# Banded attention matmuls regrouped from 128-key tiles to 64-key blocks, with narrower query windows

A Trainium2 kernel in raw Bass for eight cores, reviewed for correctness before it was run.

## The reference

~~~python
import numpy as np
import jax
import jax.numpy as jnp
def _softmax(x, axis=-1):
    return jax.nn.softmax(x, axis=axis)
def _gelu(x):
    return jax.nn.gelu(x, approximate=True)
def _silu(x):
    return jax.nn.silu(x)
def _sigmoid(x):
    return jax.nn.sigmoid(x)
def _layernorm(x, axis=-1, eps=1e-5):
    m = jnp.mean(x, axis=axis, keepdims=True)
    v = jnp.var(x, axis=axis, keepdims=True)
    return (x - m) / jnp.sqrt(v + eps)
def _scatter_add(tgt, idx, src, axis=0):
    return tgt.at[idx].add(src)
def _segment_sum(src, seg, n):
    return jax.ops.segment_sum(src, seg, n)
kernel_name = 'mk_prb_d1_jaxref_1024_ac2e21'
def setup_inputs(seed: int = 0):
    np.random.seed(seed)
    _w = jnp.asarray
    def _L0_attn_setup():
        import math
        import jax, jax.numpy as jnp
        import numpy as np
        NUM_HEADS = 8
        ATTN_STD = np.array([1.0, 2.0, 4.0, 8.0, 1.0, 2.0, 4.0, 8.0], dtype=np.float32)
        ATTN_OFFSET = np.array([-1.0, -2.0, -4.0, -8.0, -1.0, -2.0, -4.0, -8.0], dtype=np.float32)
        def _gaussian_attn_weights(qlen, dtype):
            stds = jnp.asarray(ATTN_STD, dtype=dtype)[:, None, None]
            offs = jnp.asarray(ATTN_OFFSET, dtype=dtype)[:, None, None]
            q = jnp.arange(qlen, dtype=dtype)[None, :, None]
            k = jnp.arange(qlen, dtype=dtype)[None, None, :]
            dist = k - q - offs
            inv_norm = 1.0 / (stds * math.sqrt(2.0 * math.pi))
            return inv_norm * jnp.exp(-0.5 * (dist / stds) ** 2)
        key = jax.random.key(seed)
        k1, k2, k3 = jax.random.split(key, 3)
        B, L, D = (2, 2048, 1024)
        values = jax.random.normal(k1, (B, L, D), dtype=jnp.float32)
        input_weights = 0.02 * jax.random.normal(k2, (D, D), dtype=jnp.float32)
        output_weight = 0.02 * jax.random.normal(k3, (D, D), dtype=jnp.float32)
        return {'values': values, 'input_weights': input_weights, 'output_weight': output_weight}
    _L0_attn_in = _L0_attn_setup()
    def _L0_ffn_setup():
        import jax, jax.numpy as jnp
        import numpy as np
        B, S, D = (4, 2048, 1024)
        N_EXPERTS, EXPERT_SIZE = (16, 256)
        WIDTH = N_EXPERTS * EXPERT_SIZE
        key = jax.random.key(seed)
        k_x, k_w1, k_w2, k_g = jax.random.split(key, 4)
        x = jax.random.normal(k_x, (B, S, D), dtype=jnp.float32)
        w1 = jax.random.normal(k_w1, (D, WIDTH), dtype=jnp.float32) / np.sqrt(D).astype(np.float32)
        b1 = jnp.zeros((WIDTH,), dtype=jnp.float32)
        w2 = jax.random.normal(k_w2, (WIDTH, D), dtype=jnp.float32) / np.sqrt(WIDTH).astype(np.float32)
        b2 = jnp.zeros((D,), dtype=jnp.float32)
        return {'x': x, 'w1': w1, 'b1': b1, 'w2': w2, 'b2': b2}
    _L0_ffn_in = _L0_ffn_setup()
    _d = {
        "L0_attn_values": _L0_attn_in["values"],
        "L0_attn_input_weights": _L0_attn_in["input_weights"],
        "L0_attn_output_weight": _L0_attn_in["output_weight"],
        "L0_ffn_w1": _L0_ffn_in["w1"],
        "L0_ffn_b1": _L0_ffn_in["b1"],
        "L0_ffn_w2": _L0_ffn_in["w2"],
        "L0_ffn_b2": _L0_ffn_in["b2"],
    }
    _x0 = _d["L0_attn_values"]
    _d["L0_attn_values"] = jax.random.normal(jax.random.fold_in(jax.random.key(seed), 1), (4, 4096, 1024), dtype=_x0.dtype)
    del _x0
    return _d
def reference(L0_attn_values, L0_attn_input_weights, L0_attn_output_weight, L0_ffn_w1, L0_ffn_b1, L0_ffn_w2, L0_ffn_b2):
    def _L0_attn_ref(values, input_weights, output_weight):
        import math
        import jax, jax.numpy as jnp
        import numpy as np
        NUM_HEADS = 8
        ATTN_STD = np.array([1.0, 2.0, 4.0, 8.0, 1.0, 2.0, 4.0, 8.0], dtype=np.float32)
        ATTN_OFFSET = np.array([-1.0, -2.0, -4.0, -8.0, -1.0, -2.0, -4.0, -8.0], dtype=np.float32)
        def _gaussian_attn_weights(qlen, dtype):
            stds = jnp.asarray(ATTN_STD, dtype=dtype)[:, None, None]
            offs = jnp.asarray(ATTN_OFFSET, dtype=dtype)[:, None, None]
            q = jnp.arange(qlen, dtype=dtype)[None, :, None]
            k = jnp.arange(qlen, dtype=dtype)[None, None, :]
            dist = k - q - offs
            inv_norm = 1.0 / (stds * math.sqrt(2.0 * math.pi))
            return inv_norm * jnp.exp(-0.5 * (dist / stds) ** 2)
        B, L, D = values.shape
        H = NUM_HEADS
        pd = D // H
        v = values @ input_weights.T
        v = v.reshape(B, L, H, pd).transpose(0, 2, 1, 3)
        probs = _gaussian_attn_weights(L, values.dtype)
        attended = jnp.einsum('hqk,bhkd->bhqd', probs, v)
        attended = attended.transpose(0, 2, 1, 3).reshape(B, L, D)
        return attended @ output_weight.T
    def _L0_ffn_ref(x, w1, b1, w2, b2):
        import jax, jax.numpy as jnp
        import numpy as np
        B, S, D = (4, 2048, 1024)
        N_EXPERTS, EXPERT_SIZE = (16, 256)
        WIDTH = N_EXPERTS * EXPERT_SIZE
        h = jax.nn.relu(jnp.einsum('bsd,dw->bsw', x, w1) + b1)
        return jnp.einsum('bsw,wd->bsd', h, w2) + b2
    x = L0_attn_values
    xn = _layernorm(x, axis=-1)
    x = x + _L0_attn_ref(xn, L0_attn_input_weights, L0_attn_output_weight) + _L0_ffn_ref(xn, L0_ffn_w1, L0_ffn_b1, L0_ffn_w2, L0_ffn_b2)
    return x
~~~

## The kernel before

This version passed the check below.

~~~python
import math
import numpy as np
import concourse.bass as bass
import concourse.mybir as mybir
from concourse.bass_utils import run_bass_kernel_spmd
F32 = mybir.dt.float32
BF16 = mybir.dt.bfloat16
AF = mybir.ActivationFunctionType
ALU = mybir.AluOpType
B, S, D, WID, NH = 4, 4096, 1024, 4096, 8
EPS = 1e-5
OWN = 2048
NT = 17
TOK = NT * 128
NO = 16
STD = [1.0, 2.0, 4.0, 8.0]
OFF = [-1.0, -2.0, -4.0, -8.0]
REACH = [16, 30, 62, 124]
PCOL = [128 + 2 * r for r in REACH]
POFF = [sum(PCOL[:k]) for k in range(4)]
GW = PCOL[3]
BASE = 16512
ACC_AT = 0
XN_AT = ACC_AT + 16 * 4096
WIN_AT = XN_AT + 8 * TOK * 2
V_AT = WIN_AT + 16384
ATT_AT = V_AT + NT * 2048
WOUT_AT = ATT_AT + 32768
MISC_AT = WOUT_AT + 16384
NPIECE = 4
PW = WID // NPIECE
PB = PW // 128
VORDER = [(0, 0, 256), (1, 0, 256), (0, 256, 256), (1, 256, 256), (2, 0, 256), (2, 256, 256),
          (0, 512, 256), (1, 512, 256), (2, 512, 256), (3, 0, 256), (3, 256, 256), (3, 512, 256),
          (0, 768, 256), (1, 768, 256), (2, 768, 256), (3, 768, 256)]
XT = 9
NP = 5
NSLOT = 6
VORDER += [(t, gq * 512, 512) for t in range(4, NT) for gq in range(2)]
NF2 = 32 * NPIECE + 1
def out_group(g2):
    if g2 >= NF2 - 2:
        return NO - 1, 512 + 256 * (g2 - (NF2 - 2)), 256
    o, gq = divmod(g2 % 32, 2)
    return o, gq * 512, 512
ROOT_BEHIND = {16: 7, 17: 8, 19: 9, 20: 10, 21: 11, 22: 12, 23: 13, 25: 14, 26: 15, 27: 16}
def groups_of(t):
    return max(i for i, g in enumerate(VORDER) if g[0] <= t) + 1
def build_nc():
    nc = bass.Bass("TRN2", target_bir_lowering=False)
    xp = nc.dram_tensor("xp", [TOK, D], F32, kind="ExternalInput").ap()
    w1 = nc.dram_tensor("w1", [D, WID], F32, kind="ExternalInput").ap()
    w2 = nc.dram_tensor("w2", [WID, D], F32, kind="ExternalInput").ap()
    wint = nc.dram_tensor("wint", [4, 2, 128, 1024], F32, kind="ExternalInput").ap()
    woutt = nc.dram_tensor("woutt", [D, D], F32, kind="ExternalInput").ap()
    small = nc.dram_tensor("small", [128, 36], F32, kind="ExternalInput").ap()
    b2t = nc.dram_tensor("b2t", [128, D], F32, kind="ExternalInput").ap()
    out = nc.dram_tensor("out", [OWN, D], F32, kind="ExternalOutput").ap()
    def at(name, cols, dt, off):
        return nc.alloc_sbuf_tensor_at(name, [128, cols], dt, offset=BASE + off).ap()
    acc = [at(f"acc{i}", 1024, F32, ACC_AT + i * 4096) for i in range(NO)]
    xn = at("xn", 8 * TOK, BF16, XN_AT)
    win_sb = at("win_sb", 8192, BF16, WIN_AT)
    vt = at("vt", NT * 1024, BF16, V_AT)
    att = at("att", 8 * OWN, BF16, ATT_AT)
    wout_sb = at("wout_sb", 8192, BF16, WOUT_AT)
    xntm = [at(f"xntm{i}", 1024, BF16, ATT_AT + (0, 2048, 4096, 6144, 28672, 30720)[i]) for i in range(NSLOT)]
    g0 = at("g0", GW, F32, ATT_AT + 8192)
    psq = [at(f"psq{k}", PCOL[k], F32, ATT_AT + 12288 + k * 1536) for k in range(4)]
    xh = at("xh", 1024, F32, ATT_AT + 24576)
    w1p = [at(f"w1p{i}", 8 * PW, BF16, (WIN_AT, V_AT + 16384)[i]) for i in range(2)]
    w2p = [at(f"w2p{i}", PB * 1024, BF16, (V_AT, ATT_AT + 16384)[i]) for i in range(2)]
    hid = [at(f"hid{i}", PB * 512, BF16, ATT_AT + i * 8192) for i in range(2)]
    b2_sb = at("b2_sb", 1024, F32, MISC_AT)
    prob = at("prob", sum(PCOL), BF16, MISC_AT + 4096)
    id_sb = at("id_sb", 128, BF16, MISC_AT + 6144)
    small_sb = at("small_sb", 36, F32, MISC_AT + 6400)
    one_sb = at("one_sb", 1, F32, MISC_AT + 7680)
    eps_sb = at("eps_sb", 1, F32, MISC_AT + 7744)
    lninv = at("lninv", 4, F32, MISC_AT + 7776)
    pre_sb = at("pre_sb", 1, F32, MISC_AT + 7712)
    st6 = [at(f"st6{i}", 12, F32, MISC_AT + 6592 + i * 64) for i in range(2)]
    mv = at("mv", 2 * NT, F32, MISC_AT + 6720)
    ve = at("ve", NT, F32, MISC_AT + 6880)
    rs = at("rs", NT, F32, MISC_AT + 6976)
    nw = at("nw", NT, F32, MISC_AT + 7072)
    i0 = at("i0", 128, F32, MISC_AT + 7168)
    def xin(t):
        return acc[t] if t < NO else xh
    pb = [nc.alloc_psum_tensor(f"pb{i}", [128, 512], F32).ap() for i in range(8)]
    ptr = [pb[6 + i].bitcast(BF16) for i in range(2)]
    sem = nc.alloc_semaphore
    s_x = [sem(f"s_x{i}") for i in range(NT)]
    s_i0, s_id, s_one, s_small, s_b2 = sem("s_i0"), sem("s_id"), sem("s_one"), sem("s_small"), sem("s_b2")
    s_win = [sem(f"s_win{i}") for i in range(4)]
    s_wout = sem("s_wout")
    s_w1 = [sem(f"s_w1{i}") for i in range(2)]
    s_w2 = [sem(f"s_w2{i}") for i in range(2)]
    s_iota, s_prob, s_step = sem("s_iota"), sem("s_prob"), sem("s_step")
    s_var, s_r0, s_root, s_xn = sem("s_var"), sem("s_r0"), sem("s_root"), sem("s_xn")
    s_xt, s_xfm = sem("s_xt"), sem("s_xfm")
    s_xd = [sem(f"s_xd{t}") for t in range(XT, NT)]
    s_vmm, s_vev = sem("s_vmm"), sem("s_vev")
    s_amm, s_ata, s_atd = sem("s_amm"), sem("s_ata"), sem("s_atd")
    s_omm, s_xb, s_y = sem("s_omm"), sem("s_xb"), sem("s_y")
    s_f1, s_relu, s_f2, s_fin = sem("s_f1"), sem("s_relu"), sem("s_f2"), sem("s_fin")
    s_o = sem("s_o")
    with nc.Block() as block:
        @block.sync
        def _(sync):
            sync.dma_start(xin(0)[:, :], xp[0:128, :]).then_inc(s_x[0], 16)
            sync.wait_ge(s_x[6], 16)
            sync.dma_start(small_sb[:, :], small[:, :]).then_inc(s_small, 16)
            sync.wait_ge(s_x[NT - 1], 16)
            for t in range(XT, NT):
                sync.wait_ge(s_xn, t + 1)
                sync.dma_start_transpose(
                    xn.rearrange("p (c n) -> p c n", c=8)[:, :, t * 128:(t + 1) * 128],
                    xntm[t % NSLOT][:, :]).then_inc(s_xd[t - XT], 16)
            sync.wait_ge(s_wout, 16)
            sync.dma_start(b2_sb[:, :], b2t[:, :]).then_inc(s_b2, 16)
            for g2 in range(32 * (NPIECE - 1), NF2):
                o, col, n = out_group(g2)
                sync.wait_ge(s_fin, g2 + 1)
                sync.dma_start(out[o * 128:(o + 1) * 128, col:col + n],
                               acc[o][:, col:col + n]).then_inc(s_o, 16)
            sync.wait_ge(s_o, 16 * (NF2 - 32 * (NPIECE - 1)))
            sync.nop()
        @block.gpsimd
        def _(g):
            def load_x(t):
                g.dma_start(xin(t)[:, :], xp[t * 128:(t + 1) * 128, :]).then_inc(s_x[t], 16)
            def load_win(q):
                g.dma_start(win_sb.rearrange("p (q h n) -> p q h n", q=4, h=2)[:, q, :, :],
                            wint[q].rearrange("h p n -> p h n")).then_inc(s_win[q], 16)
            load_x(1)
            load_win(0)
            g.iota(i0[:, :], pattern=[[-1, 128]], base=0, channel_multiplier=1,
                   allow_small_or_imprecise_dtypes=True).then_inc(s_i0, 1)
            load_x(2)
            load_win(1)
            load_x(3)
            load_win(2)
            load_x(4)
            load_win(3)
            for t in range(5, NT):
                load_x(t)
            g.iota(g0[:, :], pattern=[[-1, GW]], base=REACH[3], channel_multiplier=1,
                   allow_small_or_imprecise_dtypes=True).then_inc(s_iota, 1)
            def root(t):
                r, q, ve1 = rs[:, t:t + 1], nw[:, t:t + 1], ve[:, t:t + 1]
                g.wait_ge(s_r0, t + 1)
                done = 4 * (t - NP)
                g.tensor_scalar(ve1, mv[:, 2 * t + 1:2 * t + 2], float(np.float32(EPS)), None,
                                op0=ALU.add).then_inc(s_step, 1)
                g.tensor_tensor(q, r, r, op=ALU.mult).then_inc(s_step, 1)
                g.wait_ge(s_step, done + 2)
                g.tensor_tensor(q, q, ve1, op=ALU.mult).then_inc(s_step, 1)
                g.wait_ge(s_step, done + 3)
                g.tensor_scalar(q, q, -0.5, 1.5, op0=ALU.mult, op1=ALU.add).then_inc(s_step, 1)
                g.wait_ge(s_step, done + 4)
                g.tensor_tensor(r, r, q, op=ALU.mult).then_inc(s_root, 1)
            for t in range(NP, NT):
                root(t)
            g.wait_ge(s_xd[NT - 1 - XT], 16)
            g.dma_start(wout_sb.rearrange("p (c n) -> p c n", c=8),
                        woutt.rearrange("(c p) n -> p c n", p=128)).then_inc(s_wout, 16)
            def load_w1(p):
                g.dma_start(
                    w1p[p % 2].rearrange("p (c n) -> p c n", c=8),
                    w1.rearrange("(c p) n -> p c n", p=128)[:, :, p * PW:(p + 1) * PW]
                ).then_inc(s_w1[p % 2], 16)
            def load_w2(p):
                g.dma_start(
                    w2p[p % 2].rearrange("p (c n) -> p c n", c=PB),
                    w2.rearrange("(c p) n -> p c n", p=128)[:, p * PB:(p + 1) * PB, :]
                ).then_inc(s_w2[p % 2], 16)
            g.wait_ge(s_amm, 24)
            load_w1(0)
            g.wait_ge(s_amm, 32)
            load_w2(0)
            g.wait_ge(s_b2, 16)
            for o in range(NO):
                g.wait_ge(s_y, 2 * (o + 1))
                g.tensor_tensor(acc[o][:, :], acc[o][:, :], b2_sb[:, :], op=ALU.add).then_inc(s_xb, 1)
            g.wait_ge(s_omm, 32)
            load_w1(1)
            load_w2(1)
            for p in range(2, NPIECE):
                g.wait_ge(s_f1, 4 * PB * (p - 1))
                load_w1(p)
                g.wait_ge(s_f2, 32 * (p - 1))
                load_w2(p)
        @block.tensor
        def _(pe):
            def transposes(t):
                pe.wait_ge(s_xn, t + 1)
                if t >= 2:
                    pe.wait_ge(s_xfm, t - 1)
                for dc in range(8):
                    mm = pe.transpose(ptr[t % 2][:, dc * 128:(dc + 1) * 128],
                                      xntm[t % NSLOT][:, dc * 128:(dc + 1) * 128], id_sb[:, :])
                mm.then_inc(s_xt, 1)
            def values(i):
                t, col, n = VORDER[i]
                q, nq = col // 256, n // 256
                if t < XT:
                    pe.wait_ge(s_xfm, t + 1)
                else:
                    pe.wait_ge(s_xd[t - XT], 16)
                if t == 0:
                    pe.wait_ge(s_win[q], 16)
                if i >= 4:
                    pe.wait_ge(s_vev, i - 3)
                for dc in range(8):
                    mm = pe.matmul(
                        pb[i % 4][:, 0:n],
                        xn[:, dc * TOK + t * 128:dc * TOK + (t + 1) * 128],
                        win_sb.rearrange("p (q c n) -> p q c n", q=4, c=8)[:, q:q + nq, dc, :],
                        start=(dc == 0), stop=(dc == 7))
                mm.then_inc(s_vmm, 1)
            def attend(c):
                pe.wait_ge(s_vev, groups_of(4 * c + 4))
                if c == 0:
                    pe.wait_ge(s_prob, 4)
                for h in range(NH):
                    a = 8 * c + h
                    k, r = h % 4, REACH[h % 4]
                    if a >= 4:
                        pe.wait_ge(s_ata if a % 2 == 0 else s_atd, a // 2 - 1)
                    tiles = [t for t in range(4 * c - 1, 4 * c + 5) if t >= 0]
                    for t in tiles:
                        left = 128 * t - r
                        lo, hi = max(512 * c, left), min(512 * c + 512, left + PCOL[k])
                        mm = pe.matmul(
                            pb[4 + a % 4][:, lo - 512 * c:hi - 512 * c],
                            vt[:, t * 1024 + h * 128:t * 1024 + (h + 1) * 128],
                            prob[:, POFF[k] + lo - left:POFF[k] + hi - left],
                            start=(t == tiles[0]), stop=(t == tiles[-1]), skip_group_check=True)
                    mm.then_inc(s_amm, 1)
            def project(c):
                pe.wait_ge(s_ata, 4 * (c + 1))
                pe.wait_ge(s_atd, 4 * (c + 1))
                if c == 0:
                    pe.wait_ge(s_wout, 16)
                    pe.wait_ge(s_vev, len(VORDER))
                for og in range(8 * c, 8 * c + 8):
                    o, gq = divmod(og, 2)
                    if og >= 4:
                        pe.wait_ge(s_y, og - 3)
                    for h in range(NH):
                        mm = pe.matmul(
                            pb[og % 4][:, :],
                            att[:, h * OWN + o * 128:h * OWN + (o + 1) * 128],
                            wout_sb[:, h * 1024 + gq * 512:h * 1024 + (gq + 1) * 512],
                            start=(h == 0), stop=(h == 7))
                    mm.then_inc(s_omm, 1)
            def widen(p, c):
                for b in range(PB):
                    g1 = (4 * p + c) * PB + b
                    if g1 == 0:
                        pe.wait_ge(s_ata, 16)
                        pe.wait_ge(s_atd, 16)
                    if g1 >= 4:
                        pe.wait_ge(s_relu, g1 - 3)
                    if c == 0 and b == 0:
                        pe.wait_ge(s_w1[p % 2], 16 * (p // 2 + 1))
                    for dc in range(8):
                        col = dc * PW + b * 128
                        mm = pe.matmul(
                            pb[4 + g1 % 4][:, :], w1p[p % 2][:, col:col + 128],
                            xn[:, dc * TOK + c * 512:dc * TOK + (c + 1) * 512],
                            start=(dc == 0), stop=(dc == 7))
                    mm.then_inc(s_f1, 1)
            def narrow(p, c):
                i = 4 * p + c
                pe.wait_ge(s_relu, PB * (i + 1))
                if c == 0:
                    pe.wait_ge(s_w2[p % 2], 16 * (p // 2 + 1))
                for g2 in range(8 * i, NF2 if i == 4 * NPIECE - 1 else 8 * i + 8):
                    o, col, n = out_group(g2)
                    tt = o % 4
                    if g2 == 0:
                        pe.wait_ge(s_y, 32)
                    if g2 >= 4:
                        pe.wait_ge(s_fin, g2 - 3)
                    for b in range(PB):
                        mm = pe.matmul(
                            pb[g2 % 4][:, 0:n],
                            hid[i % 2][:, b * 512 + tt * 128:b * 512 + (tt + 1) * 128],
                            w2p[p % 2][:, b * 1024 + col:b * 1024 + col + n],
                            start=(b == 0), stop=(b == PB - 1))
                    mm.then_inc(s_f2, 1)
            def warm(n):
                for _ in range(n):
                    pe.matmul(pb[5][:, 0:128], id_sb[:, :], id_sb[:, :], start=True, stop=True)
            pe.wait_ge(s_id, 1)
            warm(44)
            transposes(0)
            warm(36)
            values(0)
            transposes(1)
            warm(14)
            values(1)
            warm(14)
            values(2)
            transposes(2)
            for i in range(3, 7):
                values(i)
            transposes(3)
            for i in range(7, 12):
                values(i)
            transposes(4)
            for i in range(12, 16):
                values(i)
            for t in range(4, NT):
                values(2 * t + 8)
                if t + 1 < XT:
                    transposes(t + 1)
                values(2 * t + 9)
            attend(0)
            attend(1)
            attend(2)
            project(0)
            attend(3)
            project(1)
            project(2)
            project(3)
            widen(0, 0)
            for i in range(4 * NPIECE):
                if i + 1 < 4 * NPIECE:
                    widen(*divmod(i + 1, 4))
                narrow(*divmod(i, 4))
        @block.vector
        def _(v):
            def stats(t):
                v.wait_ge(s_x[t], 16)
                v.bn_stats(st6[t % 2][:, 0:6], xin(t)[:, 0:512])
                v.bn_stats(st6[t % 2][:, 6:12], xin(t)[:, 512:1024])
                v.drain()
                if t >= NP:
                    v.bn_aggr(mv[:, 2 * t:2 * t + 2], st6[t % 2][:, :]).then_inc(s_var, 1)
                    return
                v.bn_aggr(mv[:, 2 * t:2 * t + 2], st6[t % 2][:, :])
                v.drain()
                v.tensor_scalar(ve[:, t:t + 1], mv[:, 2 * t + 1:2 * t + 2], float(np.float32(EPS)),
                                None, op0=ALU.add).then_inc(s_var, 1)
            def normalise(t):
                r, q = rs[:, t:t + 1], nw[:, t:t + 1]
                if t >= NP:
                    v.wait_ge(s_root, t - NP + 1)
                else:
                    v.wait_ge(s_r0, t + 1)
                    v.scalar_tensor_tensor(q, r, ve[:, t:t + 1], r, op0=ALU.mult, op1=ALU.mult)
                    v.drain()
                    v.tensor_scalar(q, q, -0.5, 1.5, op0=ALU.mult, op1=ALU.add)
                    v.drain()
                    v.tensor_mul(r, r, q)
                    v.drain()
                if NSLOT <= t < XT + NSLOT:
                    v.wait_ge(s_xt, t - NSLOT + 1)
                elif t >= XT + NSLOT:
                    v.wait_ge(s_xd[t - NSLOT - XT], 16)
                v.tensor_scalar(xntm[t % NSLOT][:, :], xin(t)[:, :], mv[:, 2 * t:2 * t + 1], r,
                                op0=ALU.subtract, op1=ALU.mult).then_inc(s_xn, 1)
            def att_odd(c):
                for a in range(8 * c + 1, 8 * c + 8, 2):
                    v.wait_ge(s_amm, a + 1)
                    col = (a % 8) * OWN + c * 512
                    v.tensor_copy(att[:, col:col + 512], pb[4 + a % 4][:, :]).then_inc(s_atd, 1)
            def residual(c):
                for og in range(8 * c, 8 * c + 8):
                    o, gq = divmod(og, 2)
                    dst = acc[o][:, gq * 512:(gq + 1) * 512]
                    v.wait_ge(s_omm, og + 1)
                    v.tensor_tensor(dst, pb[og % 4][:, :], dst, op=ALU.add).then_inc(s_y, 1)
            v.memset(eps_sb[:, :], float(np.float32(EPS)))
            for k in range(4):
                v.memset(lninv[:, k:k + 1], -math.log(STD[k] * math.sqrt(2.0 * math.pi)))
            v.memset(one_sb[:, :], 1.0).then_inc(s_one, 1)
            v.wait_ge(s_i0, 1)
            v.tensor_scalar(id_sb[:, :], i0[:, :], 0.0, None, op0=ALU.is_equal).then_inc(s_id, 1)
            for t in range(5):
                stats(t)
                normalise(t)
            stats(5)
            for t in range(5, NT):
                if t + 1 < NT:
                    stats(t + 1)
                normalise(t)
            att_odd(0)
            att_odd(1)
            att_odd(2)
            residual(0)
            att_odd(3)
            residual(1)
            residual(2)
            residual(3)
            for g2 in range(NF2):
                o, col, n = out_group(g2)
                dst = acc[o][:, col:col + n]
                if g2 < 32 and col == 0:
                    v.wait_ge(s_xb, o + 1)
                v.wait_ge(s_f2, g2 + 1)
                v.tensor_tensor(dst, pb[g2 % 4][:, 0:n], dst, op=ALU.add).then_inc(s_fin, 1)
        @block.scalar
        def _(sc):
            def rstd(t):
                r = rs[:, t:t + 1]
                sc.wait_ge(s_var, t + 1)
                if t >= NP:
                    sc.activation(r, mv[:, 2 * t + 1:2 * t + 2], AF.Ln, bias=eps_sb[:, 0:1])
                else:
                    sc.activation(r, ve[:, t:t + 1], AF.Ln)
                sc.drain()
                sc.activation(r, r, AF.Exp, scale=-0.5).then_inc(s_r0, 1)
            def xn_out(t):
                sc.wait_ge(s_xt, t + 1)
                sc.copy(xn.rearrange("p (c n) -> p c n", c=8)[:, :, t * 128:(t + 1) * 128],
                        ptr[t % 2][:, :].rearrange("p (c n) -> p c n", c=8)).then_inc(s_xfm, 1)
            def value_out(i):
                t, col, n = VORDER[i]
                sc.wait_ge(s_vmm, i + 1)
                sc.copy(vt[:, t * 1024 + col:t * 1024 + col + n], pb[i % 4][:, 0:n]).then_inc(s_vev, 1)
            def kernel_row(k):
                lo = REACH[3] - REACH[k]
                if k == 0:
                    sc.wait_ge(s_iota, 1)
                    sc.wait_ge(s_small, 16)
                sc.activation(psq[k][:, :], g0[:, lo:lo + PCOL[k]], AF.Square,
                              bias=one_sb[:, 0:1], scale=small_sb[:, 32 + k:33 + k])
                sc.drain()
                sc.activation(prob[:, POFF[k]:POFF[k] + PCOL[k]], psq[k][:, :], AF.Exp,
                              bias=lninv[:, k:k + 1], scale=-0.5).then_inc(s_prob, 1)
            def att_even(c):
                for a in range(8 * c, 8 * c + 8, 2):
                    sc.wait_ge(s_amm, a + 1)
                    col = (a % 8) * OWN + c * 512
                    sc.copy(att[:, col:col + 512], pb[4 + a % 4][:, :]).then_inc(s_ata, 1)
            sc.wait_ge(s_one, 1)
            sc.activation(pre_sb[:, :], one_sb[:, :], AF.Ln)
            rstd(0)
            xn_out(0)
            rstd(1)
            value_out(0)
            xn_out(1)
            rstd(2)
            value_out(1)
            value_out(2)
            xn_out(2)
            value_out(3)
            rstd(3)
            for i in range(4, 7):
                value_out(i)
            xn_out(3)
            value_out(7)
            rstd(4)
            for i in range(8, 12):
                value_out(i)
            xn_out(4)
            rstd(5)
            value_out(12)
            value_out(13)
            rstd(6)
            value_out(14)
            value_out(15)
            for t in range(4, NT):
                value_out(2 * t + 8)
                if t + 1 < XT:
                    xn_out(t + 1)
                if 2 * t + 8 in ROOT_BEHIND:
                    rstd(ROOT_BEHIND[2 * t + 8])
                value_out(2 * t + 9)
                if 2 * t + 9 in ROOT_BEHIND:
                    rstd(ROOT_BEHIND[2 * t + 9])
                if 10 <= t < 14:
                    kernel_row(t - 10)
            for c in range(4):
                att_even(c)
            sc.wait_ge(s_small, 16)
            for g1 in range(4 * NPIECE * PB):
                i, b = divmod(g1, PB)
                blk = (i // 4) * PB + b
                sc.wait_ge(s_f1, g1 + 1)
                sc.activation(hid[i % 2][:, b * 512:(b + 1) * 512], pb[4 + g1 % 4][:, :], AF.Relu,
                              bias=small_sb[:, blk:blk + 1]).then_inc(s_relu, 1)
    return nc
_NC_CACHE = None
def kernel(L0_attn_values, L0_attn_input_weights, L0_attn_output_weight,
           L0_ffn_w1, L0_ffn_b1, L0_ffn_w2, L0_ffn_b2):
    global _NC_CACHE
    x = np.asarray(L0_attn_values, dtype=np.float32)
    wint = np.asarray(L0_attn_input_weights, dtype=np.float32).T.reshape(2, 4, 128, 4, 256)
    wint = np.ascontiguousarray(wint.transpose(3, 0, 2, 1, 4)).reshape(4, 2, 128, 1024)
    woutt = np.ascontiguousarray(np.asarray(L0_attn_output_weight, dtype=np.float32).T)
    w1 = np.ascontiguousarray(np.asarray(L0_ffn_w1, dtype=np.float32))
    w2 = np.ascontiguousarray(np.asarray(L0_ffn_w2, dtype=np.float32))
    b1 = np.asarray(L0_ffn_b1, dtype=np.float32)
    b2 = np.asarray(L0_ffn_b2, dtype=np.float32)
    b2t = np.ascontiguousarray(np.broadcast_to(b2[None, :], (128, D)))
    if _NC_CACHE is None:
        _NC_CACHE = build_nc()
    nc = _NC_CACHE
    in_maps = []
    for c in range(8):
        b = c // 2
        if c % 2 == 0:
            xp = np.ascontiguousarray(x[b, :TOK])
            sgn = 1.0
        else:
            xp = np.ascontiguousarray(x[b, S - TOK:][::-1])
            sgn = -1.0
        small = np.empty((128, 36), dtype=np.float32)
        small[:, :32] = b1.reshape(32, 128).T
        small[:, 32:] = [sgn / std for std in STD]
        in_maps.append(dict(xp=xp, w1=w1, w2=w2, wint=wint, woutt=woutt,
                            small=small, b2t=b2t))
    res = run_bass_kernel_spmd(nc, in_maps, core_ids=list(range(8)))
    outp = np.empty((B, S, D), dtype=np.float32)
    for c in range(8):
        b = c // 2
        o = res.results[c]["out"]
        if c % 2 == 0:
            outp[b, :OWN] = o
        else:
            outp[b, OWN:] = o[::-1]
    return outp
~~~

## The change

The Gaussian attention weights are a narrow band, so a 128-key tile multiplies many entries that are practically zero. The change splits each key tile into two 64-key halves, taken at partitions 0–63 and 64–127 of `vt` and `prob`. Each half gets only the query window it can reach, `64 + 2 * r` columns. Each half fills half of the TensorE rows, so neighbouring halves can share the array, while the existing probability table, PSUM banks and semaphores stay as they were.

~~~diff
--- before.py
+++ after.py
@@ -228,16 +228,20 @@
                     k, r = h % 4, REACH[h % 4]
                     if a >= 4:
                         pe.wait_ge(s_ata if a % 2 == 0 else s_atd, a // 2 - 1)
                     tiles = [t for t in range(4 * c - 1, 4 * c + 5) if t >= 0]
-                    for t in tiles:
-                        left = 128 * t - r
-                        lo, hi = max(512 * c, left), min(512 * c + 512, left + PCOL[k])
+                    blocks = [j for j in range(8 * c - 2, 8 * c + 10) if j >= 0 and 64 * j + 64 + r > 512 * c and 64 * j - r < 512 * c + 512]
+                    for j in blocks:
+                        t, half = divmod(j, 2)
+                        left = 64 * j - r
+                        lo, hi = max(512 * c, left), min(512 * c + 512, left + 64 + 2 * r)
+                        off = POFF[k] + lo - (128 * t - r)
+                        p0 = 64 * half
                         mm = pe.matmul(
                             pb[4 + a % 4][:, lo - 512 * c:hi - 512 * c],
-                            vt[:, t * 1024 + h * 128:t * 1024 + (h + 1) * 128],
-                            prob[:, POFF[k] + lo - left:POFF[k] + hi - left],
-                            start=(t == tiles[0]), stop=(t == tiles[-1]), skip_group_check=True)
+                            vt[p0:p0 + 64, t * 1024 + h * 128:t * 1024 + (h + 1) * 128],
+                            prob[p0:p0 + 64, off:off + hi - lo],
+                            start=(j == blocks[0]), stop=(j == blocks[-1]), skip_group_check=True)
                     mm.then_inc(s_amm, 1)
             def project(c):
                 pe.wait_ge(s_ata, 4 * (c + 1))
                 pe.wait_ge(s_atd, 4 * (c + 1))
~~~

## The check

The check is the build for the chip, then a run in the instruction-level simulator with its race detector on. The run must end, and the outputs must be finite and agree with the reference within bounds. The ways it can end:

A. it passes
B. a data race: two accesses to the same memory (SBUF, PSUM or DRAM) that nothing orders, a PSUM bank conflict among them
C. a semaphore race: a wait that different increments can meet, or an increment or clear that is not ordered with a wait and can change what the wait sees
D. deadlock or hang: instructions wait on each other for ever, whether the build finds the cycle, the simulator stops, or the run times out
E. NaN or inf turns up in an output or on the way
F. wrong values: finite, but they differ from the reference by more than the check allows
G. a read of memory that was never written or still holds another tile's data, or an access out of bounds
H. the build refuses the kernel: no space, an operand or instruction that the hardware rules do not allow, or a check of the builder such as low-precision accumulation
I. the chip stops the program with an error

## The review, before the run

Only `attend` changes, so the review covers its operands, its PSUM banks and the counts around it.

**Indices into `prob`.** Row p, column n of a table stands for key 128t+p and query 128t-r+n. The new `off = POFF[k] + lo - (128 * t - r)` keeps that origin. An unclipped half 0 uses columns 0..64+2r. Half 1 uses 64..128+2r, which ends exactly at `PCOL[k]`. `lhsT` and `rhs` take the same rows `p0:p0 + 64`. Safe.

**Block list.**
- For r=124 and c≥1, the blocks run from 8c-2 to 8c+9. The first writes columns 0..60 and the last 452..512.
- Block 8c-3 would end at -4 and block 8c+10 would start at 516, so the range misses nothing.
- For r=16, the blocks are 8c-1..8c+8. Block 8c-1 writes 0..16 and block 8c writes 0..80.
- No window is empty, and every query column is covered by the block that contains it.
- The highest key tile is 4c+4, or 16 at c=3. It exists, and `pe.wait_ge(s_vev, groups_of(4 * c + 4))` covers it. Safe.

**Numerics.** Dropped entries have |k-q| > r. That is at least about 14 standard deviations from the shifted centre for every head, so the loss is negligible.

**Written bits.** Only `blocks[0]` has `start`. It clears the bits of the whole bank on all four quadrants, since the output has 128 partitions. Later blocks overwrite fresh columns and add on shared ones. In program order the sum is right and all 512 columns are written before evacuation. No NaN or stale read is expected.

**Semaphores.** One `mm.then_inc(s_amm, 1)` per head remains, 32 in all. The waits at `a + 1`, 24 and 32 still match. Bank reuse is held by `pe.wait_ge(s_ata if a % 2 == 0 else s_atd, a // 2 - 1)`. Matmuls complete in program order, so the last block's increment stands for the head.

**Build rules.** A 64-row operand starting at partition 0 or 64 is a legal row position. Outputs start at PSUM partition 0, each within one bank. bf16 operands and fp32 output are unchanged.

**Least trusted place: two row tiles writing one bank.** Before the change, every matmul used all 128 rows, so consecutive matmuls on a bank belonged to one row tile. Now `p0 = 64 * half` alternates between rows 0–63 and 64–127, while every block of a head writes `pb[4 + a % 4]`.

Take c=1, h=0, r=16:
- j=7 (upper rows, `start`) writes columns 0..16.
- j=8 (lower rows) writes 0..80.
- j=9 (upper rows) writes 48..144.

Neighbours share columns as well as the bank and all four quadrants. For r=124 the interior windows are 312 columns wide and move by 64, so they overlap by 248.

The Trainium skill's "TensorE: Matmul & The Clock Gate" says matmuls in different row tiles run concurrently, starting about 4 ns apart. Its "PSUM — Partial Sum Buffer" page says different row tiles may not access one bank at the same time, that hardware does not arbitrate, and that software must order them. The measured result is a collision error at 4 or more columns, and silently wrong sums at 1–2. The smallest window here is 16 columns.

Nothing closes this. There is no wait or drain between blocks, and the only increment follows the whole loop. `skip_group_check=True` orders nothing. In-order completion does not prevent overlapping writes. A safe form would give the two halves separate banks and add them at evacuation, or order each change of row tile.

The remaining doubt is whether the race detector models concurrent row tiles. If it treats TensorE as serial, the arithmetic above is correct and the run passes.

Chances: A 0.40, B 0.50, C 0.01, D 0.01, E 0.01, F 0.02, G 0.01, H 0.03, I 0.01.

Forecast: B

## The result

The version failed with a data race.

~~~text
PsumBankConflict: PSUM bank conflict (core 0): PE WRITE(pb4) and the earlier PE WRITE(pb4) both use PSUM bank 4, partitions 0-31, and nothing orders them: the earlier instruction is PE instruction #517 and engine PE is only synchronized with PE instructions through #484. PSUM collision: two Tensor Engine matmuls from different row tiles (stationary operands at SBUF partitions 0 and 64, tiling mode 64x128) write the same PSUM bank quadrant (partitions 0-127 and 0-127) without ordering. The PE array runs different row tiles of one tiling mode concurrently; on trn2 this is NRT error 1004 (PSUM_COLLISION) at 4 or more fp32 columns per matmul and silently wrong sums at 1-2 columns. Order the two with a semaphore wait, or put them on different banks. (neuron-cc's scheduler fences such pairs, in a pass concourse does not run; Tile serializes the accesses to each PSUM bank.)
Prior Instruction I-993 :  PE Matmult out=[dt.float32@pb4_set:[[512, 128], [1, 80]]] in=[dt.bfloat16@prob_83_set+16:[[976, 64], [1, 80]], dt.bfloat16@vt_61_set:[[17408, 64], [1, 128]]] start_tensor_calc=True stop_tensor_calc=False tile_size=(64, 128) tile_position=(0, 0) 
Current Instruction I-994 :  PE Matmult out=[dt.float32@pb4_set+48:[[512, 128], [1, 96]]] in=[dt.bfloat16@prob_83_set+62528:[[976, 64], [1, 96]], dt.bfloat16@vt_61_set+1114112:[[17408, 64], [1, 128]]] start_tensor_calc=False stop_tensor_calc=False tile_size=(64, 128) tile_position=(64, 0) 
~~~

## Why

**The fault.** Three new lines and one unchanged line cause it together.
- `p0 = 64 * half` alternates between 0 and 64 from one block to the next, because `blocks` holds consecutive j.
- `vt[p0:p0 + 64, ...]` and `prob[p0:p0 + 64, ...]` then start at those partitions, so consecutive matmuls lie in different row tiles of the 64x128 mode.
- `pb[4 + a % 4]` does not depend on the half, so both row tiles write the same bank. With 128 output partitions they write it in all four quadrants.

**The reported pair, counted out.** It is `attend(0)`, h=0, j=0 and j=1, where r=16, a=0 and the bank is `pb[4]`.
- j=0: left=-16, lo=0, hi=80 and off=0-(0-16)=16. The tool prints 80 columns, `prob_83_set+16`, `start_tensor_calc=True` and `tile_position=(0, 0)`.
- j=1: left=48, lo=48, hi=144 and off=64. A row of `prob` holds 160+188+252+376=976 elements, and 64·976+64=62528, the printed offset. For `vt`, 64·17408=1114112 also matches. The output starts at column 48 and the position is `(64, 0)`.

The two outputs share columns 48..80. The message speaks of the bank quadrant, though, so disjoint columns would not have helped.

**Why nothing orders them.** The waits in `attend` stand before the j loop: `s_vev`, `s_prob`, and from a=4 the evacuation wait. The only increment, `mm.then_inc(s_amm, 1)`, follows the loop. Between j=0 and j=1 PE therefore learns nothing about the completion of j=0. That agrees with #517 being the earlier matmul while PE is synchronized only through #484. The same alternation recurs for every neighbouring pair of blocks in every head, and this is merely the first.

Before the change each matmul took all 128 partitions of `vt` and `prob`. There was one row tile, and that version passed.

**What has nothing to do with it.** `off`, the window limits and the range of `blocks` are consistent with the printed operands. `skip_group_check=True` was there before and orders nothing. The bank-reuse wait orders head a against head a-4, not blocks within a head.

**Repair.** No repair is shown. The one with a run behind it is to restore the 128-key loop over `tiles`.

One repair that keeps the 64-key windows (not run) is to sort `blocks` by `j % 2`, so that each head changes row tile once. The last lower-half matmul increments a new semaphore by 1, and PE waits for a + 1 on it before the first upper-half matmul. `start` and `stop` stay on the first and last block of the sorted list. That would be a real ordering and not a silenced check.

It also gives up the overlap of the two halves inside a head. In moving columns, an unclipped key tile then costs 2·96=192 against 160 at r=16, and 2·312=624 against 376 at r=124. Reverting looks the better choice.

**Not settled.** The run stopped at this pair, so the output values of the changed version are unknown. Whether anything later would also be refused is not shown either. The message does not name the code of #484, but 108 warm matmuls, 72 transposes and 336 value matmuls, 516 in all, precede `attend(0)`, so by count #484 is the last matmul of `values(37)`, whose evacuation `values(41)` waits for.

## On a chip

Yes, it would do harm on a chip. The Trainium skill's "PSUM — Partial Sum Buffer" page reports, as measured, that unordered writes from different row tiles into one bank and quadrant end with error 1004 at four or more columns per matmul, and the tool message says the same; the narrowest window here is 16 columns. This kernel itself was not run on a chip.

## The review in hindsight

The forecast was right. The deciding step was to see that `p0 = 64 * half` alternates row tiles "while every block of a head writes `pb[4 + a % 4]`", and then to look for a wait between blocks and find none. The review also refused to take in-order completion as an ordering of the writes. Its example used c=1; the tool stopped earlier, at c=0, on the same pattern.

It gave A 0.40 because it doubted that the race detector models concurrent row tiles. The run shows that it does.

One proposed remedy has a real flaw: "separate banks and add them at evacuation". With one bank per half, the windows of one parity are 128 columns apart but only 96 wide at r=16 and 124 at r=30. Each bank would keep columns that the head never wrote, and the add would read them. Evacuation would also need two steps, since a VectorE instruction may take only one tensor input from PSUM.

## What to carry to other kernels

When a change slices the contraction dimension of a matmul, note the start partition of the stationary operand for each instruction: a different start is a different row tile, which may run at the same time as its neighbour. For every pair of row tiles of one tiling mode, check that they write different banks or different quadrants of a bank, or that a semaphore wait on the completion of the earlier write or an explicit drain stands between them. Program order on TensorE, disjoint columns and a single increment on the last matmul do not supply that order. If the halves must be serialised anyway, recount the moving columns, because the split may then cost more than the full-height tile.
